# A change to a kernel

A Trainium2 kernel in raw Bass. Each change is traced through the code before it is run; then its result is given, and at the end why.

## The inputs

The reference program's inputs, by name, type and shape:

~~~text
x: float32 [4, 256, 256]
ctx_2048: float32 [4, 256, 256]
itok_BxS_13_99985: int32 [4, 256]
L0_attn_Wq: float32 [256, 256]
L0_attn_Wk: float32 [256, 256]
L0_attn_Wv: float32 [256, 256]
L0_attn_Wo: float32 [256, 256]
L0_xattn_gamma: float32 []
L0_ffn_w_up: float32 [512, 256]
L0_ffn_w_down: float32 [256, 512]
L1_attn_Wq: float32 [256, 32, 64]
L1_attn_bq: float32 [32, 64]
L1_attn_Wk: float32 [256, 8, 64]
L1_attn_bk: float32 [8, 64]
L1_attn_Wv: float32 [256, 8, 64]
L1_attn_bv: float32 [8, 64]
L1_attn_Wo: float32 [32, 64, 256]
L1_attn_bo: float32 [256]
L1_attn_sinks: float32 [32]
L1_ffn_gate_w: float32 [32, 256]
L1_ffn_Wg: float32 [32, 256, 96]
L1_ffn_Wu: float32 [32, 256, 96]
L1_ffn_Wd: float32 [32, 96, 256]
L1_ffn_cWg: float32 [16, 256, 128]
L1_ffn_cWu: float32 [16, 256, 128]
L1_ffn_cWd: float32 [16, 128, 256]
~~~

## The kernel

This version passes the check below. Parts that the changes do not touch are left out, as marked.

~~~python
import numpy as np
import concourse.bass as bass
from concourse import mybir
from contextlib import ExitStack
F32 = mybir.dt.float32
F32R = mybir.dt.float32r
BF16 = mybir.dt.bfloat16
U32 = mybir.dt.uint32
ALU = mybir.AluOpType
ACT = mybir.ActivationFunctionType
AX = mybir.AxisListType
B, S, D = 4, 256, 256
P = 128
NT = B * S // P
KD = D // P
H0, DK0 = 16, 16
HX, DX = 8, 32
I0 = 512
H1, HKV, D1 = 32, 8, 64
NQ1, NKV1 = H1 * D1, HKV * D1
NE, INTER = 32, 96
NC, CINTER = 16, 128
TOPK = 4
# ... lines 24 to 27 left out
INV_SQRT32 = float(np.float32(1.0) / np.sqrt(np.float32(32.0)))
MAGIC = 12582912.0
def need(eng, sem, value):
    if not (isinstance(value, int) and value <= 0):
        eng.wait_ge(sem, value)
def hold(eng, passed):
    eng.sem_inc(passed, 1)
class Chain:
    def __init__(self, eng, sem):
        self.eng, self.sem, self.n = eng, sem, 0
# ... lines 38 to 41 left out
class Store:
    def __init__(self, nc, stack, passing=True):
        self.nc, self.stack, self.passing = nc, stack, passing
    def sb(self, name, shape, dt=F32):
        return self.stack.enter_context(self.nc.sbuf_tensor(name, shape, dt))
    def ps(self, name, shape, dt=F32):
        return self.stack.enter_context(self.nc.psum_tensor(name, shape, dt))
    spent = []
    def sem(self, name):
        sem = self.nc.alloc_semaphore(name)
        if self.passing:
            Store.spent.append(sem)
        return sem
def recycle(nc):
    nc.clear_and_free_semaphores(Store.spent)
    Store.spent.clear()
    nc.all_engine_barrier()
def spread(pool, KM, keys, heads):
    shape = [P, KM.shape[1], S]
    return pool.tensor_tensor(KM, keys.unsqueeze(1).to_broadcast(shape),
                              heads.unsqueeze(2).to_broadcast(shape), ALU.mult)
def attention(nc, consts, name, units, stage_q, stage_k, stage_v, out_of, *, width, pairs, mask=None, causal=False,
              scale=1.0, sinks_of=None):
    NB = units // 2
    with ExitStack() as stack:
        st = Store(nc, stack)
        nq = 2 if pairs else 1
        Qs = st.sb(name + "_Qs", [P, 2, nq, S])
        nk = 2 if pairs else 4
        KM = st.sb(name + "_KM", [P, 2, nk, S])
        Vs = st.sb(name + "_Vs", [P, 2, 2, 64 if pairs else 128])
        Sm = st.sb(name + "_Sm", [P, 2, 4, S])
        Pr = st.sb(name + "_Pr", [P, 4, 4, S])
        PT = st.sb(name + "_PT", [P, 2, 4, 2, P])
        mx = st.sb(name + "_mx", [P, 4, 4])
        nm = st.sb(name + "_nm", [P, 4, 4])
        den = st.sb(name + "_den", [P, 4, 4])
        rd = st.sb(name + "_rd", [P, 4, 4])
        sk = st.sb(name + "_sk", [P, 4, 4])
        es = st.sb(name + "_es", [P, 4, 4])
        psS = st.ps(name + "_psS", [P, 2, 4, S])
        psT = st.ps(name + "_psT", [P, 4, 2, P])
        psO = st.ps(name + "_psO", [P, 2, 512])
# ... lines 85 to 88 left out
        scored = st.sem(name + "_scored")
        maxed = st.sem(name + "_maxed")
        shifted = st.sem(name + "_shifted")
        expd = st.sem(name + "_expd")
        summed = st.sem(name + "_summed")
        recip = st.sem(name + "_recip")
        normed = st.sem(name + "_normed")
        turned = st.sem(name + "_turned")
        copied_a = st.sem(name + "_copied_a")
        copied_v = st.sem(name + "_copied_v")
        mixed = st.sem(name + "_mixed")
        passed_p = st.sem(name + "_passed_p")
        passed_v = st.sem(name + "_passed_v")
        stored = st.sem(name + "_stored")
        ident = consts["ident"]
        block = stack.enter_context(nc.Block())
# ... lines 105 to 121 left out
        def _(pool):
            pool.memset(Vs[:], 0.0).then_inc(cleared, 1)
            for w in range(2):
                stage_k(pool, KM[:, w], w, w, 0).then_inc(staged_k, 1)
            def norm(k, u):
                pool.wait_ge(recip, k + 1)
                p = Pr[:, u % 4, :, 0:keys(u)]
                pool.tensor_tensor(p, p, rd[:, u % 4, :].unsqueeze(2).to_broadcast([P, 4, keys(u)]),
                                   ALU.mult).then_inc(normed, 1)
            def rounds(I, last_round):
                for u in range(4):
                    k = 4 * I + u
                    if u % 2 == 1 and not last_round:
                        pool.wait_ge(scored, k + 1)
# ... lines 136 to 144 left out
        def _(pe):
            def body(k, u, I):
                if current(I):
# ... lines 148 to 157 left out
                    last.then_inc(scored, 1)
                if lags(k, u, I, 3) and (current(I) or u < 3):
                    v = (u - 3) % 4
                    pe.wait_ge(normed, k - 2)
# ... lines 162 to 167 left out
                    last.then_inc(turned, 1)
                if lags(k, u, I, 4):
                    v = u
                    pe.wait_ge(copied_a, k - 3)
                    pe.wait_ge(copied_v, k - 3)
# ... lines 173 to 185 left out
                    last.then_inc(mixed, 1)
            over_steps(pe, body)
        @block.scalar
        def _(act):
            def body(k, u, I):
                if lags(k, u, I, 3) and (current(I) or u < 3):
                    v = (u - 3) % 4
                    act.wait_ge(turned, k - 2)
                    need(act, mixed, k - 4)
                    n = keys(v) // P
                    nc.scalar.activation(PT[:, v % 2, 0:2, 0:n, :], psT[:, 0:2, 0:n, :],
                                         ACT.Copy).then_inc(copied_a, 1)
                if u % 2 == 0 and lags(k, u, I, 2) and (current(I) or u < 2):
# ... lines 199 to 202 left out
                    stage_v(Vs[:, r], 2 * I + u // 2 - 1, r, I - r).then_inc(staged_v, 1)
                if current(I):
                    act.wait_ge(shifted, k + 1)
                    need(act, turned, k - 3)
                    n = keys(u)
                    for h in range(4):
                        src = Sm[:, u % 2, h, 0:n] if mask is not None else psS[:, u % 2, h, 0:n]
                        last = nc.scalar.activation(Pr[:, u, h, 0:n], src, ACT.Exp,
                                                    bias=nm[:, u, h:h + 1], scale=scale,
                                                    accum_out=den[:, u, h:h + 1])
                    if sinks_of is not None:
                        last = nc.scalar.activation(es[:, u, :], sk[:, u, :], ACT.Exp)
                    last.then_inc(expd, 1)
            over_steps(act, body)
        @block.vector
        def _(dve):
            for w in range(2):
                stage_q(Qs[:, w], w, w, 0).then_inc(staged_q, 1)
            def body(k, u, I):
                if current(I):
                    dve.wait_ge(scored, k + 1)
                    hold(dve, passed_v)
                    n = keys(u)
                    if mask is not None:
                        for h in range(4):
                            last = nc.vector.tensor_tensor_reduce(
                                out=Sm[:, u % 2, h, 0:n], in0=psS[:, u % 2, h, 0:n],
                                in1=mask[:, u % 2, 0:n], scale=1.0, scalar=-3.0e38, op0=ALU.add,
                                op1=ALU.max, accum_out=mx[:, u, h:h + 1])
                    else:
                        last = nc.vector.tensor_reduce(mx[:, u, :], psS[:, u % 2, :, :], AX.X, ALU.max)
                    last.then_inc(maxed, 1)
                before = lags(k, u, I, 1) and (current(I) or u < 1)
                v = (u - 1) % 4
                if before:
                    dve.wait_ge(expd, k)
                    if sinks_of is not None:
                        nc.vector.tensor_tensor(den[:, v, :], den[:, v, :], es[:, v, :],
                                                ALU.add).then_inc(summed, 1)
                if current(I):
                    dve.wait_ge(maxed, (2 * k if sinks_of else k) + 1)
                    if sinks_of is None:
                        nc.vector.tensor_scalar(nm[:, u, :], mx[:, u, :], -scale, None,
                                                ALU.mult).then_inc(shifted, 1)
                    else:
                        sinks, negs = sinks_of(2 * I + u // 2, u // 2, I)
                        nc.vector.scalar_tensor_tensor(out=nm[:, u, :], in0=mx[:, u, :], scalar=-1.0,
                                                       in1=negs, op0=ALU.mult,
                                                       op1=ALU.min).then_inc(maxed, 1)
                if before:
                    if sinks_of is not None:
                        dve.wait_ge(summed, k)
                    nc.vector.reciprocal(rd[:, v, :], den[:, v, :]).then_inc(recip, 1)
                if current(I) and sinks_of is not None:
                    dve.wait_ge(maxed, 2 * k + 2)
                    nc.vector.tensor_tensor(sk[:, u, :], nm[:, u, :], sinks, ALU.add).then_inc(shifted, 1)
                if lags(k, u, I, 3) and (current(I) or u < 3):
                    v = (u - 3) % 4
                    dve.wait_ge(turned, k - 2)
                    need(dve, mixed, k - 4)
                    n = keys(v) // P
                    nc.vector.tensor_copy(PT[:, v % 2, 2:4, 0:n, :],
                                          psT[:, 2:4, 0:n, :]).then_inc(copied_v, 1)
                if lags(k, u, I, 4):
                    v = u
                    dve.wait_ge(mixed, k - 3)
                    src = psO[:, v % 2, 0:2 * P].rearrange("p (j q) -> p j q", j=2) if pairs else psO[:, v % 2, 0:P]
                    w = 2 * I - 2 + u // 2
                    nc.vector.tensor_copy(out_of(w, v % 2), src).then_inc(stored, 1)
# ... lines 272 to 277 stand in the diff
        self.R = st.sb(name + "_R", [P, NT, D])
        self.stats = st.sb(name + "_stats", [P, NT, 6])
        self.mv = st.sb(name + "_mv", [P, NT, 2])
        self.std = st.sb(name + "_std", [P, NT])
        self.rstd = st.sb(name + "_rstd", [P, NT])
        self.eps = consts["eps"]
        self.has_var = st.sem(name + "_has_var")
        self.has_std = st.sem(name + "_has_std")
        self.chain_sem = st.sem(name + "_dve")
        self.normed = st.sem(name + "_normed")
    def begin(self, dve):
        self.chain = Chain(dve, self.chain_sem)
    def stat(self, t, last=None):
        self.chain.link(self.nc.vector.bn_stats(self.stats[:, t, :], self.R[:, t, :]))
        done = self.nc.vector.bn_aggr(self.mv[:, t, :], self.stats[:, t, :])
        if t == NT - 1 if last is None else last:
            done.then_inc(self.has_var, 1)
    def stats_of(self, tiles):
        for t in tiles:
            done = self.nc.vector.bn_stats(self.stats[:, t, :], self.R[:, t, :])
        self.chain.link(done)
        for t in tiles:
            done = self.nc.vector.bn_aggr(self.mv[:, t, :], self.stats[:, t, :])
        done.then_inc(self.has_var, 1)
    def root(self, act):
        act.wait_ge(self.has_var, 1)
        self.nc.scalar.activation(self.std[:, :], self.mv[:, :, 1], ACT.Sqrt,
                                  bias=self.eps[:, 0:1]).then_inc(self.has_std, 1)
    def apply(self, dve, out):
        dve.wait_ge(self.has_std, 1)
        self.chain.link(self.nc.vector.reciprocal(self.rstd[:, :], self.std[:, :]))
        for t in range(NT):
            self.nc.vector.tensor_scalar(out[:, t, :], self.R[:, t, :], self.mv[:, t, 0:1],
                                         self.rstd[:, t:t + 1], ALU.subtract,
                                         ALU.mult).then_inc(self.normed, 1)
def staggered(stages):
    for time in range(NT + len(stages) - 1):
        for s in reversed(range(len(stages))):
            if 0 <= time - s < NT and stages[s] is not None:
                stages[s](time - s)
class Ternary:
    def __init__(self, st):
        self.TU = st.sb("TU", [P, KD, I0], BF16)
        self.TD = st.sb("TD", [P, I0 // P, D], BF16)
        self.scale = st.sb("w_scale", [P, 2])
def project_0(nc, c, XT, W0, QT, KT, V, WU, WD, ternary, loads):
    with ExitStack() as stack:
        st = Store(nc, stack)
        ps = st.ps("p0_ps", [P, 8, 512])
# ... lines 327 to 339 left out
        block = stack.enter_context(nc.Block())
# ... lines 341 to 365 left out
        def _(dve):
            flat = [WU.rearrange("p k n -> p (k n)"), WD.rearrange("p k n -> p (k n)")]
            dve.wait_ge(loads["consts"], 16)
            for i, (a, half, n) in enumerate(jobs):
                dve.wait_ge(made, i + 1)
                need(dve, roped, i - 1)
                for sw, T, table in ((0, T1, c["cos0"]), (1, T2, c["sin0"])):
                    nc.vector.tensor_tensor(
                        T[:, i % 2, :].rearrange("p (b s) -> p b s", b=2),
                        ps[:, 2 * (i % 2) + sw, :].rearrange("p (b s) -> p b s", b=2),
                        table.unsqueeze(1).to_broadcast([P, 2, S]), ALU.mult).then_inc(rot, 1)
# ... lines 377 to 395 left out
        def _(pool):
            for i, (a, half, n) in enumerate(jobs):
                pool.wait_ge(rot, 2 * (i + 1))
                out = (QT, KT)[a].rearrange("p (b h) s -> p b h s", h=KD)[:, 2 * n:2 * n + 2, half, :]
                pool.tensor_tensor(out, T1[:, i % 2, :].rearrange("p (b s) -> p b s", b=2),
                                   T2[:, i % 2, :].rearrange("p (b s) -> p b s", b=2),
                                   ALU.add).then_inc(roped, 1)
        @block.scalar
        def _(act):
            for t in range(NT):
                act.wait_ge(v_made, t + 1)
                out = V.rearrange("p (b g) k c -> p b g k c", g=4)[:, t // 2, :, t % 2, :]
                nc.scalar.activation(out, ps[:, 4 + t % 4, 0:D].rearrange("p (g c) -> p g c", g=4),
                                     ACT.Copy).then_inc(v_kept, 1)
def output_norm(nc, c, name, X, product, tiles_in=None):
    with ExitStack() as stack:
        st = Store(nc, stack)
        ps = st.ps(name + "_ps", [P, 4, 512])
# ... lines 414 to 416 left out
        block = stack.enter_context(nc.Block())
        @block.tensor
        def _(pe):
            for t in range(NT):
                need(pe, taken, t - 3)
                product(pe, ps[:, t % 4, 0:D], t).then_inc(made, 1)
        @block.vector
        def _(dve):
            ln.begin(dve)
            for t in range(NT):
                dve.wait_ge(made, t + 1)
                nc.vector.tensor_tensor(ln.R[:, t, :], ps[:, t % 4, 0:D], X[:, t, :],
                                        ALU.add).then_inc(taken, 1)
                dve.wait_ge(taken, t + 1)
                ln.stat(t)
            ln.apply(dve, X)
        @block.scalar
        def _(act):
            ln.root(act)
def cross_norm(nc, c, X, Y, gamma):
    with ExitStack() as stack:
        st = Store(nc, stack)
        ln = Norm(nc, c, st, "lx")
        block = stack.enter_context(nc.Block())
        @block.vector
        def _(dve):
            ln.begin(dve)
            for t in range(NT):
                last = nc.vector.scalar_tensor_tensor(
                    out=ln.R[:, t, :], in0=Y[:, t, :], scalar=gamma[:, 0:1], in1=X[:, t, :],
                    op0=ALU.mult, op1=ALU.add)
            ln.chain.link(last)
            ln.stats_of(range(NT))
            ln.apply(dve, X)
        @block.scalar
        def _(act):
            ln.root(act)
def feed_forward_0(nc, c, X, HAD, ternary, loads):
    with ExitStack() as stack:
        st = Store(nc, stack)
# ... lines 457 to 465 left out
        half = st.sb("ff_half", [P, 4, P])
# ... lines 467 to 487 left out
        ident, identb = c["ident"], c["identb"]
# ... lines 489 to 495 left out
        block = stack.enter_context(nc.Block())
# ... lines 497 to 556 left out
        def _(act):
            def keep_xt(t):
                act.wait_ge(s["xT"], t + 1)
                need(act, s["rot"], t)
                nc.scalar.activation(xt[:, :, :], psX[:, 0:D].rearrange("p (k t) -> p k t", k=KD),
                                     ACT.Copy).then_inc(s["xt"], 1)
            def round1(t):
                act.wait_ge(s["q1"], t + 1)
                need(act, s["q1T"], t)
                nc.scalar.activation(q1b[:, :], q1[:, :], ACT.Copy, bias=-MAGIC).then_inc(s["q1b"], 1)
            def keep_q1(t):
                act.wait_ge(s["q1T"], t + 1)
                need(act, s["up"], t)
                nc.scalar.activation(q1T[:, :, :], psQ[:, 0:D].rearrange("p (k t) -> p k t", k=KD),
                                     ACT.Copy).then_inc(s["q1Tc"], 1)
            def relu(t):
                act.wait_ge(s["up"], t + 1)
                nc.scalar.activation(hr[:, :], psU[:, :], ACT.Relu,
                                     scale=dq[:, 0, t:t + 1]).then_inc(s["hr"], 1)
# ... lines 576 to 578 left out
            def keep_h(t):
                act.wait_ge(s["hT"], t + 1)
                need(act, s["rot2"], t)
                nc.scalar.activation(hT[:, :, :], psH[:, :, :], ACT.Copy).then_inc(s["hTc"], 1)
            def keep_rot2(t):
                act.wait_ge(s["rot2"], t + 1)
                need(act, s["mixed"], t - 1)
                nc.scalar.activation(z[:, t % 2], psR2.rearrange("p (b n) -> p b n", b=4),
                                     ACT.Copy).then_inc(s["rot2c"], 1)
            def round2(t):
                act.wait_ge(s["q2"], t + 1)
                need(act, s["q2T"], t)
                nc.scalar.activation(q2b[:, :], q2[:, :], ACT.Copy, bias=-MAGIC).then_inc(s["q2b"], 1)
            def keep_q2(t):
                act.wait_ge(s["q2T"], t + 1)
                need(act, s["down"], t)
                nc.scalar.activation(q2T[:, :, :], psQ2[:, 0:I0].rearrange("p (k t) -> p k t", k=4),
                                     ACT.Copy).then_inc(s["q2Tc"], 1)
# ... lines 597 to 600 left out
        def _(pool):
            link = Chain(pool, s["pool"]).link
            def mix(t):
                pool.wait_ge(s["rot2c"], t + 1)
                need(pool, s["mixed"], t)
                r = t % 2
                pool.tensor_tensor(half[:, 0::2, :], z[:, r, 0::2, :], z[:, r, 1::2, :], ALU.add)
                link(pool.tensor_tensor(half[:, 1::2, :], z[:, r, 0::2, :], z[:, r, 1::2, :], ALU.subtract))
                need(pool, s["q2"], t - 1)
                pool.tensor_tensor(full[:, r, 0:2, :], half[:, 0:2, :], half[:, 2:4, :], ALU.add)
                pool.tensor_tensor(full[:, r, 2:4, :], half[:, 0:2, :], half[:, 2:4, :],
                                   ALU.subtract).then_inc(s["mixed"], 1)
            for t in range(NT):
                mix(t)
        @block.vector
        def _(dve):
            ln.begin(dve)
            link = ln.chain.link
            def quantise(jobs):
# ... lines 620 to 635 left out
                each(lambda i, t, src, out, norm, done: nc.vector.tensor_scalar(
                    out, out, -127.0, MAGIC, ALU.max, ALU.add).then_inc(s[done], 1))
            def quantise_both(time):
                jobs = []
                if 0 <= time - 6 < NT:
                    dve.wait_ge(s["mixed"], time - 5)
# ... lines 642 to 649 left out
            def take(t):
                dve.wait_ge(s["down"], t + 1)
                nc.vector.scalar_tensor_tensor(out=ln.R[:, t, :], in0=psY[:, 0:D],
                                               scalar=dq[:, 1, t:t + 1], in1=X[:, t, :],
                                               op0=ALU.mult, op1=ALU.add).then_inc(s["taken"], 1)
# ... lines 655 to 661 left out
def project_1(nc, c, X, W1, BIAS, QT, KT, V, loads):
    CH = (NQ1 + 2 * NKV1) // 512
    with ExitStack() as stack:
        st = Store(nc, stack)
# ... lines 666 to 670 left out
        ps = st.ps("p1_ps", [P, 2, 512])
        psX = st.ps("p1_psX", [P, 512])
        psT = st.ps("p1_psT", [P, 2, 2, 512])
# ... lines 674 to 680 left out
        turned = st.sem("p1_turned")
        kept = st.sem("p1_kept")
        block = stack.enter_context(nc.Block())
# ... lines 684 to 688 left out
        def _(pe):
# ... lines 690 to 696 left out
            def turn(r):
                t, ch = rotary[r]
                pe.wait_ge(roped, r + 1)
                need(pe, kept, r - 1)
                for j in range(4 if ch < 4 else 8):
                    last = nc.tensor.transpose(psT[:, r % 2, j // 4, (j % 4) * P:(j % 4 + 1) * P],
                                               qr[:, r % 2, j * P:(j + 1) * P], c["ident"][:, :])
                last.then_inc(turned, 1)
# ... lines 705 to 724 left out
        def _(act):
# ... lines 726 to 731 left out
            for r, (t, ch) in enumerate(rotary):
# ... lines 733 to 735 left out
                at = slice((t % 2) * P, (t % 2 + 1) * P)
# ... lines 737 to 790 left out
        def _(pool):
            for i, (t, ch) in enumerate(chunks):
                if (t, ch) not in seq:
                    continue
                r = seq[(t, ch)]
                pool.wait_ge(biased, i + 1)
                need(pool, roped, r - 1)
                pool.tensor_tensor(T1[:, r % 2, :].rearrange("p (h d) -> p h d", h=8),
                                   qs[:, r % 2, :].rearrange("p (h d) -> p h d", h=8),
                                   c["cos1"][:, t % 2, :].unsqueeze(1).to_broadcast([P, 8, D1]),
                                   ALU.mult).then_inc(cosd, 1)
def token_experts(nc, c, X, CT, TOK, GW, tiles, loads, rows):
    with ExitStack() as stack:
        st = Store(nc, stack)
# ... lines 805 to 818 left out
        turned = (psX, psA)
# ... lines 820 to 825 left out
        block = stack.enter_context(nc.Block())
        @block.sync
        def _(sp):
            sp.wait_ge(ln.normed, NT)
            sp.dma_start(rows.rearrange("(t p) d -> p t d", p=P), X[:]).then_inc(in_rows, 16)
            sp.wait_ge(in_rows, 16)
# ... lines 832 to 943 left out
def route(nc, c, tiles):
    with ExitStack() as stack:
        st = Store(nc, stack)
# ... lines 947 to 955 left out
        before = st.sb("ro_before", [P, P], BF16)
# ... lines 957 to 959 left out
        first = st.sb("ro_first", [P, NE])
# ... lines 961 to 976 left out
        block = stack.enter_context(nc.Block())
# ... lines 978 to 1004 left out
        def _(act):
            nc.scalar.activation(before[:, :], c["before"], ACT.Copy)
            nc.scalar.activation(ones[:, :], c["ones"], ACT.Copy).then_inc(s["bf16"], 1)
            act.wait_ge(s["shift"], 1)
            for t in range(NT):
                nc.scalar.activation(ex[:, t, :], lg[:, t, :], ACT.Exp, bias=nmx[:, t:t + 1])
        @block.gpsimd
        def _(pool):
            for k in range(TOPK):
                which = slice(k * NT, (k + 1) * NT)
                pool.wait_ge(s["located"], k + 1)
                pool.tensor_tensor(in_tile[:, which, :], in_tile[:, which, :].bitcast(F32),
                                   c["pairs"][:, which].unsqueeze(2).to_broadcast([P, NT, NTILE]),
                                   ALU.mult).then_inc(s["numbered"], 1)
        @block.vector
        def _(dve):
# ... lines 1021 to 1040 left out
            nc.vector.tensor_reduce(nmx[:, :], lg[:, :, :], AX.X, ALU.max, negate=True).then_inc(s["shift"], 1)
# ... lines 1042 to 1059 left out
            link(nc.vector.tensor_scalar(over[:, :], end[0:NTILE, :], c["pairs"][0:NTILE, 0:1], None, ALU.is_lt))
            nc.vector.tensor_reduce(owner[:, 1:2], over.rearrange("p (c g) -> p c g", g=2)[:, :, 1], AX.X, ALU.add)
            nc.vector.tensor_reduce(owner[:, 0:1], over[:, :], AX.X, ALU.add).then_inc(s["owned"], 1)
# ... lines 1063 to 1085 left out
class Weights:
    def __init__(self, st):
        self.w_in = st.sb("w_in", [P, NE * KD, 2 * INTER])
        self.c_in = st.sb("c_in", [P, NC * KD, 2 * CINTER])
        self.w_out = st.sb("w_out", [P, NE, D])
        self.c_out = st.sb("c_out", [P, NC, D])
LAG = 6
class Tiles:
    def __init__(self, st):
        self.owner = st.sb("ti_owner", [1, NTILE + 8], mybir.dt.int32)
        self.chunk = st.sb("ti_chunk", [1, NTILE + 8], mybir.dt.int32)
        self.index = st.sb("ti_index", [P, NTILE + 8, 2], U32)
        self.lg = st.sb("ti_lg", [P, NT, NE])
        self.sc = st.sb("ti_sc", [P, NT, NE])
        self.ex = st.sb("ti_ex", [P, NT, NE])
        self.sel = st.sb("ti_sel", [P, TOPK, NT, NE])
        self.weight = st.sb("ti_weight", [P, TOPK, NT])
        self.total = st.sb("ti_total", [P, NT])
def experts(nc, c, tiles, W, rows, pairs, loads):
    NB = NTILE // 4
    with ExitStack() as stack:
        st = Store(nc, stack)
# ... lines 1108 to 1127 left out
        block = stack.enter_context(nc.Block())
# ... lines 1129 to 1142 left out
        def _(pool):
# ... lines 1144 to 1146 left out
            def aim(n, K, J):
# ... lines 1148 to 1151 left out
                pool.tensor_copy(index[:, 2 * n:2 * n + 2, :],
                                 tiles.index[:, bass.ds(K + 2 * n, 2), :]).then_inc(s["aimed"], 1)
# ... lines 1154 to 1246 left out
        def _(act):
            def body(k, u, I):
                now = lagging(k, u, I, 0)
                if now:
                    act.wait_ge(s["xturned"], k + 1)
                    need(act, s["hidden"], k - 1)
                    nc.scalar.activation(xt[:, u % 2], psX[:, u % 2, 0:D].rearrange("p (k t) -> p k t", k=KD),
                                         ACT.Copy).then_inc(s["xcopied"], 1)
# ... lines 1255 to 1263 left out
                if three:
# ... lines 1265 to 1267 left out
                    nc.scalar.activation(y[:, v, :], psD[:, v % 2, 0:D], ACT.Copy).then_inc(s["ycopied"], 1)
            run(act, body, 3, peeled=2)
        @block.vector
        def _(dve):
            dve.wait_ge(s["padded"], 1)
            def body(k, u, I):
                one = lagging(k, u, I, 1)
                if one:
# ... lines 1276 to 1280 left out
                    nc.vector.scalar_tensor_tensor(out=a[:, v % 2, 1, :],
                                                   in0=psG[:, v % 2, 2 * INTER + CINTER:2 * (INTER + CINTER)],
                                                   scalar=SMALL_SCALE, in1=sg[:, v % 2, INTER:],
                                                   op0=ALU.mult, op1=ALU.mult).then_inc(s["acted"], 1)
# ... lines 1285 to 1300 left out
def combine(nc, c, X, tiles, pairs, out):
    with ExitStack() as stack:
        st = Store(nc, stack)
# ... lines 1304 to 1314 left out
        block = stack.enter_context(nc.Block())
        @block.sync
        def _(sp):
            for t in range(0, NT):
                sp.dma_start(G[:, t], view[t]).then_inc(came[t], 16)
            for n in range(2):
                sp.wait_ge(ln.normed, 4 * n + 4)
                sp.dma_start(out[4 * n:4 * n + 4].rearrange("t p d -> p t d"),
                             Z[:, 4 * n:4 * n + 4, :]).then_inc(written, 16)
            sp.wait_ge(written, 32)
        @block.scalar
        def _(act):
            for t in by_pool:
                act.wait_ge(came[t], 16)
                for k in range(TOPK):
                    last = nc.scalar.activation(G[:, t, k, :], G[:, t, k, :], ACT.Copy,
                                                scale=tiles.weight[:, k, t:t + 1])
                last.then_inc(scaled, 1)
            ln.root(act)
        @block.gpsimd
        def _(pool):
            link = Chain(pool, order).link
            for n, t in enumerate(by_pool):
                pool.wait_ge(scaled, n + 1)
                for k in range(TOPK):
                    last = pool.tensor_tensor(ln.R[:, t, :], X[:, t, :] if k == 0 else ln.R[:, t, :],
                                              G[:, t, k, :], ALU.add)
                    if k < TOPK - 1:
                        link(last)
                last.then_inc(summed, 1)
# ... lines 1345 to 1364 left out
def decoder(nc, x, xT, ctx, ctxT, tok, w0, wo0, gamma, wu, wd, had, w1, bias1, wo1, bo1, sinks, gate,
            w_in, w_out, c_in, c_out, table, out):
    stack = ExitStack()
    with stack:
        Store.spent.clear()
        top = Store(nc, stack, passing=False)
        X = top.sb("X", [P, NT, D])
        TB = top.sb("table", [P, sum(TABLE.values())])
        identb = top.sb("identb", [P, P], BF16)
        CT = top.sb("CT", [P, B, KD, D])
        TOK = top.sb("TOK", [P, NT], mybir.dt.int32)
        GM = top.sb("GM", [P, 1])
        loads = {n: top.sem("load_" + n) for n in (
            "x", "xT0", "xT1", "w0q", "w0k", "w0v", "consts", "ctx", "ctxT", "tok", "gamma", "wo0", "wff", "had", "w1",
            "bias1", "wo1", "sinks", "bo1", "gate", "w_in", "c_in", "w_out", "c_out")}
        rows = nc.dram_tensor("rows", (NT * P, D), F32, kind="Internal").ap()
        pairs = nc.dram_tensor("pairs", (TOPK * NT * P, D), F32, kind="Internal").ap()
        c, at = {}, 0
        for n, width in TABLE.items():
# ... lines 1384 to 1395 left out
        SK = ea.sb("SK", [P, H1])
        WO1 = W1.rearrange("p k n -> p (k n)")[:, 0:2 * HKV * D].rearrange("p (v o) -> p v o", o=D)
        with ExitStack() as layer0:
            l0 = Store(nc, layer0)
            CTX = l0.sb("CTX", [P, NT, D])
# ... lines 1401 to 1405 left out
            with ExitStack() as attn0:
# ... lines 1407 to 1410 left out
                KT = a0.sb("KT", [P, B * KD, S])
                V = a0.sb("V", [P, 16, 2, 64])
                AT = a0.sb("AT", [P, 16, S])
                with nc.Block() as block:
                    @block.sync
                    def _(sp):
                        xTs = xT.rearrange("(k p) s -> p k s", p=P)
                        for n in range(2):
                            sp.dma_start(XT[:, :, n * 512:(n + 1) * 512],
                                         xTs[:, :, n * 512:(n + 1) * 512]).then_inc(loads["xT%d" % n], 16)
                        sp.dma_start(TB[:], table).then_inc(loads["consts"], 16)
                        sp.dma_start(X[:], x.rearrange("t p d -> p t d")).then_inc(loads["x"], 16)
                        sp.dma_start(WO0[:], wo0.rearrange("g p o -> p g o")).then_inc(loads["wo0"], 16)
                        sp.dma_start(WU[:], wu.rearrange("(k p) o -> p k o", p=P)).then_inc(loads["wff"], 16)
                        sp.dma_start(WD[:], wd.rearrange("(k p) o -> p k o", p=P)).then_inc(loads["wff"], 16)
                        sp.dma_start(HAD[:], had.rearrange("(k p) o -> p k o", p=P)).then_inc(loads["had"], 16)
                    @block.scalar
                    def _(act):
                        for n, m in (("q", slice(0, 2)), ("k", slice(2, 4)), ("v", slice(4, 5))):
                            act.dma_start(W0[:, m], w0[m].rearrange("m (k p) o -> p m k o", p=P)
                                          ).then_inc(loads["w0" + n], 16)
                        act.dma_start(CTX[:], ctx.rearrange("t p d -> p t d")).then_inc(loads["ctx"], 16)
                        act.dma_start(CT[:], ctxT.rearrange("b (k p) s -> p (b k) s", p=P)).then_inc(loads["ctxT"], 16)
                        act.dma_start(TOK[:], tok).then_inc(loads["tok"], 16)
                        act.dma_start(GM[:], gamma.to_broadcast([P, 1])).then_inc(loads["gamma"], 16)
                        act.dma_start(W1[:], w1.rearrange("(k p) o -> p k o", p=P)).then_inc(loads["w1"], 16)
                        act.dma_start(SK[:], sinks.to_broadcast([P, H1])).then_inc(loads["sinks"], 16)
                        act.dma_start(BO1[:], bo1.to_broadcast([P, D])).then_inc(loads["bo1"], 16)
                project_0(nc, c, XT, W0, QT, KT, V, WU, WD, ternary, loads)
                def stage_q0(Qs, w, r, I):
                    return nc.vector.tensor_copy(Qs[:, 0, :], QT[:, I, :])
                def stage_k0(pool, KM, w, r, I):
                    return spread(pool, KM, KT[:, I, :], c["hm"][:, 4 * r:4 * r + 4])
                def stage_v0(Vs, w, r, I):
                    return nc.scalar.activation(
                        Vs.rearrange("p k (h d) -> p k h d", h=4)[:, :, :, 0:DK0],
                        V[:, w, :, :].rearrange("p k (h d) -> p k h d", h=4), ACT.Copy)
                attention(nc, c, "a0", 16, stage_q0, stage_k0, stage_v0,
                          lambda w, half: AT[:, w, half * P:(half + 1) * P], width=32, pairs=False,
                          mask=c["causal"], causal=True, scale=0.25)
                def product0(pe, out, t):
                    if t == 0:
                        pe.wait_ge(loads["wo0"], 16)
                    for g in range(4):
                        last = nc.tensor.matmul(out, AT[:, (t // 2) * 4 + g, (t % 2) * P:(t % 2 + 1) * P],
                                                WO0[:, g, :], start=(g == 0), stop=(g == 3))
                    return last
                with nc.Block() as block:
                    @block.vector
                    def _(dve):
                        dve.wait_ge(loads["x"], 16)
                        nc.vector.tensor_copy(identb[:], c["ident"])
                output_norm(nc, c, "o0", X, product0)
# ... lines 1464 to 1482 stand in the diff
                        dve.wait_ge(loads["gamma"], 16)
                cross_norm(nc, c, X, Y, GM)
            feed_forward_0(nc, c, X, HAD, ternary, loads)
        recycle(nc)
        with ExitStack() as layer1:
            l1 = Store(nc, layer1)
            NSK = l1.sb("NSK", [P, H1])
            QT1 = l1.sb("QT1", [P, 32, 2, S])
            KT1 = l1.sb("KT1", [P, 32, S])
            V1 = l1.sb("V1", [P, 32, 2, D1])
            with ExitStack() as proj1:
                BIAS = Store(nc, proj1).sb("BIAS", [P, NQ1 + 2 * NKV1])
                with nc.Block() as block:
                    @block.sync
                    def _(sp):
                        sp.dma_start(BIAS[:], bias1.to_broadcast([P, NQ1 + 2 * NKV1])).then_inc(loads["bias1"], 16)
                project_1(nc, c, X, W1, BIAS, QT1, KT1, V1, loads)
            with nc.Block() as block:
                @block.sync
                def _(sp):
                    sp.dma_start(WO1, wo1.rearrange("(v p) o -> p v o", p=P)).then_inc(loads["wo1"], 16)
                @block.vector
# ... lines 1505 to 1522 stand in the diff
                    dve.wait_ge(loads["bo1"], 16)
                    for t in range(NT):
                        nc.vector.tensor_tensor(X[:, t, :], X[:, t, :], BO1[:], ALU.add)
            def product1(pe, out, t):
                if t == 0:
                    pe.wait_ge(loads["wo1"], 16)
                for i in range(2 * HKV):
                    last = nc.tensor.matmul(
                        out, QT1[:, (i // 2) * B + t // 2, i % 2, (t % 2) * P:(t % 2 + 1) * P],
                        WO1[:, i, :], start=(i == 0), stop=(i == 2 * HKV - 1))
                return last
            output_norm(nc, c, "o1", X, product1)
        early.close()
        tiles = Tiles(top)
        with ExitStack() as moe:
            m = Store(nc, moe)
            W = Weights(m)
            GW = m.sb("GW", [P, KD, NE])
            with nc.Block() as block:
                @block.sync
                def _(sp):
                    sp.dma_start(GW[:], gate.rearrange("(k p) e -> p k e", p=P)).then_inc(loads["gate"], 16)
                    sp.dma_start(W.w_in[:], w_in).then_inc(loads["w_in"], 16)
                    sp.dma_start(W.c_in[:], c_in).then_inc(loads["c_in"], 16)
                    sp.dma_start(W.w_out[0:INTER], w_out).then_inc(loads["w_out"], 16)
                    sp.dma_start(W.c_out[:], c_out).then_inc(loads["c_out"], 16)
            token_experts(nc, c, X, CT, TOK, GW, tiles, loads, rows)
            route(nc, c, tiles)
            experts(nc, c, tiles, W, rows, pairs, loads)
        combine(nc, c, X, tiles, pairs, out)
def constants():
# ... lines 1554 to 1556 left out
    ang0 = np.outer(np.arange(S, dtype=f), inv0).astype(f)
    row = (part % DK0) // 2
    sign = np.where(part % 2 == 0, -1.0, 1.0).astype(f)[:, None]
    inv1 = f(1.0) / f(150000.0) ** (np.arange(D1 // 2, dtype=f) * f(2.0) / f(D1))
    ang1 = (np.arange(S, dtype=f)[:, None] * inv1[None, :]).astype(f)
    scale1 = f(D1 ** (-0.25))
    cos1 = np.repeat(np.cos(ang1), 2, axis=-1) * scale1
    sin1 = np.repeat(np.sin(ang1), 2, axis=-1) * np.tile(np.array([-1, 1], f), D1 // 2) * scale1
    q, k = np.arange(S)[:, None], np.arange(S)[None, :]
    halves = lambda m: m.reshape(2, P, -1).transpose(1, 0, 2).reshape(P, -1)
    values = dict(
        ident=np.eye(P), ones=np.ones((P, P)), hm=part[:, None] // DK0 == np.arange(8),
        hx=part[:, None] // DX == np.arange(4), pm=part[:, None] // D1 == np.arange(2),
        slots=np.tile(np.arange(P), (P, 1)), before=part[:, None] < part,
        pairs=np.arange(TOPK * NT) * P + part[:, None] + 1,
        past=2 * TOPK * NT * P + 1 + part[:, None], cos0=np.cos(ang0).T[row], sin0=np.sin(ang0).T[row] * sign,
        causal=halves(np.where(k <= q, 0.0, -1e30)), window=halves(np.where(abs(q - k) <= 128, 0.0, -1e30)),
# ... lines 1574 to 1579 left out
def arrays_of(inputs):
    g = {n: np.asarray(a) for n, a in inputs.items()}
    x, ctx = g["x"], g["ctx_2048"]
# ... lines 1583 to 1589 left out
    return dict(
        x=x.reshape(NT, P, D), xT=x.reshape(B * S, D).T, ctx=ctx.reshape(NT, P, D),
        ctxT=ctx.transpose(0, 2, 1), tok=g["itok_BxS_13_99985"].reshape(NT, P).T,
# ... lines 1593 to 1598 left out
        sinks=g["L1_attn_sinks"].reshape(1, H1), gate=g["L1_ffn_gate_w"].T,
# ... lines 1600 to 1616 left out
~~~

## The check

Each version is built for the chip and then run in the instruction-level simulator with its race detector on. The run must end, and the outputs must be finite and agree with the reference within bounds. A version can fail by a data race, a semaphore race, a deadlock, NaN or inf, wrong values, a read of memory that it has not written, or a refusal by the build. The simulator fills memory that was never written with NaN and refuses most reads of bytes that still belong to an earlier tile.

## Change 1, to the kernel above

~~~diff
--- before.py
+++ after.py
@@ -272,6 +272,175 @@
                 if u % 2 == 1 and not (isinstance(I, int) and I >= NB - 1):
                     stage_q(Qs[:, u // 2], 2 * I + 2 + u // 2, u // 2, I + 1).then_inc(staged_q, 1)
             over_steps(dve, body)
+class Heads:
+    def __init__(self, groups, rows, q, k, v, out, merged):
+        self.groups, self.rows, self.q, self.k, self.v, self.out, self.merged = groups, rows, q, k, v, out, merged
+def head_attention(nc, c, name, heads, *, mask=None, scale=1.0, sinks=None, new_sinks=()):
+    slots = 2 * heads.groups
+    R = heads.rows
+    LT = 3
+    with ExitStack() as stack:
+        st = Store(nc, stack)
+        Sm = st.sb(name + "_Sm", [P, 2, 4, S + 1]) if mask is not None else None
+        width = S + 1 if sinks is not None else S
+        Pr = st.sb(name + "_Pr", [P, 4, 4, width])
+        PT = st.sb(name + "_PT", [P, 2, 2048])
+        nm = st.sb(name + "_nm", [P, 2, 4])
+        mx = st.sb(name + "_mx", [P, 2, 4])
+        den = st.sb(name + "_den", [P, 2, 4])
+        rd = st.sb(name + "_rd", [P, 2, 4])
+        psS = st.ps(name + "_psS", [P, 4, 2, S])
+        psT = st.ps(name + "_psT", [P, 2, 2, S])
+        psO = st.ps(name + "_psO", [P, 2, 512])
+        scored = st.sem(name + "_scored")
+        maxed = st.sem(name + "_maxed")
+        shifted = st.sem(name + "_shifted")
+        sunk = st.sem(name + "_sunk")
+        expd = st.sem(name + "_expd")
+        recip = st.sem(name + "_recip")
+        normed = st.sem(name + "_normed")
+        turned = st.sem(name + "_turned")
+        copied_a = st.sem(name + "_copied_a")
+        copied_v = st.sem(name + "_copied_v")
+        mixed = st.sem(name + "_mixed")
+        stored = st.sem(name + "_stored")
+        block = stack.enter_context(nc.Block())
+        def turned_to(g, n):
+            if heads.merged:
+                kept = PT[:, g % 2, :].rearrange("p (h k j q) -> p h k j q", h=2, k=2, j=2)
+                return kept[:, n % 2, :, n // 2, :]
+            return PT[:, g % 2, :].rearrange("p (h k q) -> p h k q", h=4, k=2)[:, n]
+        @block.tensor
+        def _(pe):
+            def score(t):
+                if mask is not None:
+                    need(pe, maxed, 4 * (t - 1))
+                else:
+                    need(pe, expd, 4 * (t - 1))
+                g = t // 2
+                for qt in range(2):
+                    for u in range(2):
+                        n = 2 * (t % 2) + u
+                        last = nc.tensor.matmul(psS[:, 2 * (t % 2) + u, qt, :], heads.q(g, n, qt), heads.k(g, n),
+                                                start=True, stop=True, skip_group_check=True)
+                last.then_inc(scored, 1)
+            def turn(t):
+                pe.wait_ge(normed, t + 1)
+                for u in range(2):
+                    if u == 0:
+                        need(pe, copied_a, t)
+                    else:
+                        need(pe, copied_v, t)
+                    for qt in range(2):
+                        for kt in range(2):
+                            last = nc.tensor.transpose(psT[:, u, kt, qt * P:(qt + 1) * P],
+                                                       Pr[:, t % 4, 2 * u + qt, kt * P:(kt + 1) * P], c["ident"])
+                    last.then_inc(turned, 1)
+            def mix(g):
+                pe.wait_ge(copied_a, 2 * g + 2)
+                pe.wait_ge(copied_v, 2 * g + 2)
+                need(pe, stored, g - 1)
+                if heads.merged:
+                    kept = PT[:, g % 2, :].rearrange("p (h k n) -> p h k n", h=2, k=2)
+                    for kt in range(2):
+                        for h in range(2):
+                            last = nc.tensor.matmul(psO[h * R:(h + 1) * R, g % 2, :], heads.v(g, h, kt),
+                                                    kept[:, h, kt, :], start=(kt == 0), stop=(kt == 1))
+                else:
+                    for kt in range(2):
+                        for n in range(4):
+                            last = nc.tensor.matmul(psO[n * R:(n + 1) * R, g % 2, 0:S], heads.v(g, n, kt),
+                                                    turned_to(g, n)[:, kt, :], start=(kt == 0), stop=(kt == 1))
+                last.then_inc(mixed, 1)
+            for t in range(slots + LT + 2):
+                if t < slots:
+                    score(t)
+                if 0 <= t - LT < slots:
+                    turn(t - LT)
+                if (t - LT - 2) >= 0 and (t - LT) % 2 == 0:
+                    mix((t - LT - 2) // 2)
+        @block.vector
+        def _(dve):
+            def peak(t):
+                dve.wait_ge(scored, t + 1)
+                if mask is not None:
+                    need(dve, expd, 4 * (t - 1))
+                    for n in range(4):
+                        first = sinks(t // 2, 2 * (t % 2) + n // 2, 1) if sinks is not None else 3.0e38
+                        nc.vector.tensor_tensor_reduce(
+                            out=Sm[:, t % 2, n, 0:S], in0=psS[:, 2 * (t % 2) + n // 2, n % 2, :],
+                            in1=mask[:, n % 2, :], scale=-scale, scalar=first, op0=ALU.add, op1=ALU.min,
+                            accum_out=nm[:, t % 2, n:n + 1]).then_inc(maxed, 1)
+                else:
+                    need(dve, expd, 4 * (t - 1))
+                    nc.vector.tensor_reduce(
+                        mx[:, t % 2, :], psS[:, 2 * (t % 2):2 * (t % 2) + 2, :, :].rearrange("p u t k -> p (u t) k"),
+                        AX.X, ALU.max).then_inc(shifted, 1)
+                    dve.wait_ge(shifted, t + 1)
+                    nc.vector.tensor_scalar(nm[:, t % 2, :], mx[:, t % 2, :], -scale, None,
+                                            ALU.mult).then_inc(maxed, 4)
+            def invert(t):
+                dve.wait_ge(expd, 4 * t + 4)
+                need(dve, normed, t - 1)
+                nc.vector.reciprocal(rd[:, t % 2, :], den[:, t % 2, :]).then_inc(recip, 1)
+            def keep(t):
+                dve.wait_ge(turned, 2 * t + 2)
+                need(dve, mixed, t // 2 - 1)
+                nc.vector.tensor_copy(turned_to(t // 2, 2 * (t % 2) + 1), psT[:, 1, :, :]).then_inc(copied_v, 1)
+            def store(g):
+                dve.wait_ge(mixed, g + 1)
+                nc.vector.tensor_copy(heads.out(g), psO[:, g % 2, 0:512 if heads.merged else S]).then_inc(stored, 1)
+            for t in range(slots + LT + 2):
+                if t < slots:
+                    peak(t)
+                if 0 <= t - 1 < slots:
+                    invert(t - 1)
+                if 0 <= t - LT < slots:
+                    keep(t - LT)
+                if (t - LT - 2) >= 0 and (t - LT) % 2 == 0:
+                    store((t - LT - 2) // 2)
+        @block.scalar
+        def _(act):
+            def exps(t):
+                need(act, turned, 2 * (t - 3))
+                need(act, recip, t - 1)
+                if sinks is not None:
+                    act.wait_ge(sunk, sum(1 for s in new_sinks if s <= t))
+                for n in range(4):
+                    act.wait_ge(maxed, 4 * t + n + 1)
+                    src = Sm[:, t % 2, n, 0:width] if mask is not None else psS[:, 2 * (t % 2) + n // 2, n % 2, :]
+                    nc.scalar.activation(Pr[:, t % 4, n, :], src, ACT.Exp, bias=nm[:, t % 2, n:n + 1],
+                                         scale=scale if mask is None else -1.0,
+                                         accum_out=den[:, t % 2, n:n + 1]).then_inc(expd, 1)
+            def keep(t):
+                act.wait_ge(turned, 2 * t + 1)
+                need(act, mixed, t // 2 - 1)
+                nc.scalar.activation(turned_to(t // 2, 2 * (t % 2)), psT[:, 0, :, :],
+                                     ACT.Copy).then_inc(copied_a, 1)
+            for t in range(slots + LT):
+                if t < slots:
+                    exps(t)
+                if 0 <= t - LT < slots:
+                    keep(t - LT)
+        @block.gpsimd
+        def _(pool):
+            def sink(t):
+                need(pool, expd, 4 * (t - 1))
+                first = sinks(t // 2, 2 * (t % 2), 2)
+                pool.tensor_copy(Sm[:, t % 2, :, S].rearrange("p (u t) -> p u t", u=2),
+                                 first.unsqueeze(2).to_broadcast([P, 2, 2])).then_inc(sunk, 1)
+            def norm(t):
+                pool.wait_ge(recip, t + 1)
+                p = Pr[:, t % 4, :, 0:S]
+                pool.tensor_tensor(p, p, rd[:, t % 2, :].unsqueeze(2).to_broadcast([P, 4, S]),
+                                   ALU.mult).then_inc(normed, 1)
+            for s in new_sinks:
+                if s < 2:
+                    sink(s)
+            for t in range(slots):
+                if t + 2 in new_sinks:
+                    sink(t + 2)
+                norm(t)
 class Norm:
     def __init__(self, nc, consts, st, name):
         self.nc = nc
@@ -1464,19 +1633,16 @@
             with ExitStack() as attnx:
                 ax = Store(nc, attnx)
                 Y = ax.sb("Y", [P, NT, D])
-                def stage_qx(Qs, w, r, I):
-                    return nc.vector.tensor_copy(Qs[:, 0, :], X[:, w, :])
-                def stage_kx(pool, KM, w, r, I):
-                    if isinstance(w, int) and w == 0:
-                        pool.wait_ge(loads["ctx"], 16)
-                    return spread(pool, KM, CTX[:, w, :], c["hx"])
-                def stage_vx(Vs, w, r, I):
-                    if isinstance(w, int) and w == 0:
-                        nc.scalar.wait_ge(loads["ctxT"], 16)
-                    return nc.scalar.activation(Vs, CT[:, I, :, r * P:(r + 1) * P], ACT.Copy)
-                attention(nc, c, "ax", 8, stage_qx, stage_kx, stage_vx,
-                          lambda w, half: Y[:, w, half * P:(half + 1) * P], width=32, pairs=False,
-                          scale=INV_SQRT32)
+                with nc.Block() as block:
+                    @block.tensor
+                    def _(pe):
+                        pe.wait_ge(loads["ctx"], 16)
+                        pe.wait_ge(loads["ctxT"], 16)
+                head_attention(nc, c, "ax", Heads(
+                    8, DX, lambda g, n, qt: X[n * DX:(n + 1) * DX, g, qt * P:(qt + 1) * P],
+                    lambda g, n: CTX[n * DX:(n + 1) * DX, g, :],
+                    lambda g, n, kt: CT[:, g // 2, kt, (g % 2) * P + n * DX:(g % 2) * P + (n + 1) * DX],
+                    lambda g: Y[:, g, :], merged=False), scale=INV_SQRT32)
                 with nc.Block() as block:
                     @block.vector
                     def _(dve):
@@ -1505,18 +1671,15 @@
                 def _(dve):
                     dve.wait_ge(loads["sinks"], 16)
                     nc.vector.tensor_scalar(NSK[:], SK[:], -1.0, None, ALU.mult)
-            def stage_q1(Qs, w, r, I):
-                return nc.vector.tensor_copy(Qs, QT1[:, w, :, :])
-            def stage_k1(pool, KM, w, r, I):
-                return spread(pool, KM, KT1[:, w, :], c["pm"])
-            def stage_v1(Vs, w, r, I):
-                return nc.scalar.activation(Vs, V1[:, w, :, :], ACT.Copy)
-            def sinks_of(w, r, I):
-                at = bass.ds((I // 2) * 4, 4)
-                return SK[:, at], NSK[:, at]
-            attention(nc, c, "a1", 32, stage_q1, stage_k1, stage_v1,
-                      lambda w, half: QT1[:, w, :, half * P:(half + 1) * P], width=64, pairs=True,
-                      mask=c["window"], sinks_of=sinks_of)
+            def sinks_of(g, n, count):
+                first = (g // B) * 4 + n
+                return NSK[:, first:first + count]
+            head_attention(nc, c, "a1", Heads(
+                32, D1, lambda g, n, qt: QT1[(n % 2) * D1:(n % 2 + 1) * D1, g, n // 2, qt * P:(qt + 1) * P],
+                lambda g, n: KT1[(n % 2) * D1:(n % 2 + 1) * D1, g, :], lambda g, h, kt: V1[:, g, kt, :],
+                lambda g: QT1[:, g, :, :].rearrange("p j s -> p (j s)"), merged=True),
+                mask=c["window"], sinks=sinks_of,
+                new_sinks=[2 * B * kv + j for kv in range(HKV) for j in range(2)])
             with nc.Block() as block:
                 @block.vector
                 def _(dve):
~~~

### Trace

1. Diff, in order.
 - Adds `Heads` and `head_attention`. SBUF: `Sm`, `Pr`, `PT`, `nm`, `mx`, `den`, `rd`. PSUM: `psS`, `psT`, `psO`. Twelve semaphores.
 - Its PE program has score, turn and mix. DVE has peak, invert, keep and store. ACT has exps and keep. Pool has sink and norm.
 - "ax" loses its three stage functions with their waits on `ctx` and `ctxT`, and gains a tensor-only block plus direct slices of `X`, `CTX` and `CT`.
 - "a1" loses its staging and uses slices of `QT1`, `KT1`, `V1` and `NSK`, with 16 entries in `new_sinks`.

2. Space. `psS` is 4·2·256·4 = 8192 bytes (4 banks), `psT` 4096 (2), `psO` 4096 (2): exactly 8 banks. In a1, the new `Sm` 8224 + `Pr` 16448 + `PT` 16384 = 41056 bytes, plus 128 of small tiles. The old large buffers took 4096 + 4096 + 1024 + 8192 + 16384 + 8192 = 41984. In ax, 32768 replaces 45056. SBUF does not grow at either peak.

3. Removed waits. The ctx wait sat on Pool and the ctxT wait on ACT. Now only PE reads `CTX` and `CT` here, and `pe.wait_ge(loads["ctx"], 16)` and the ctxT wait precede the score program on the same engine. `NSK` is written by DVE in the preceding block, after the sinks wait. Both loads are ordered before their readers.

4. Operands of score. For ax, n = 2·(t%2)+u, so K = 32 starts at partitions 0, 32, 64, 96. The Trainium skill (TensorE tiling) permits all four starts. Could two row tiles hit one bank, which the PSUM page calls a collision? The bank index is `2 * (t % 2) + u` = n, so bank n only ever sees row tile n. In a1 bank n sees row half n%2. The two `qt` matmuls share a bank and a row tile, use disjoint columns and do not accumulate. No collision.

5. Operands of mix. In ax the output is `psO[n*32:(n+1)*32, g%2, 0:256]`, with four accumulation groups open over kt. Would a later start clear an earlier group's bits? The zero region is bank × quadrant by the skill's PSUM page, and each n has its own quadrant. In a1, h=0 covers quadrants 0-1, h=1 covers 2-3, and 512 fp32 columns fill exactly one bank. The sums survive.

6. Layout. Turn writes `psT[:, u, kt, qt*P..]` from `Pr[:, t%4, 2u+qt, kt*P..]`, giving keys by queries. Unmerged, ACT fills PT head 0 or 2 and DVE head 1 or 3. Merged, n maps to h=n%2, j=n//2, agreeing with q's `(n % 2) * D1` and `n // 2`. The rhs (j q) has 512 columns and lands in `QT1[:, g, :, :]` as (j s). `product1` reads block i = 2·kv+j with 128 rows, so the head number is 4kv+2j+half, which equals the sink index `(g // B) * 4 + n`. For ax, V is `CT[:, g//2, kt, (g%2)*P + n*32..]`, the old unit w = 2I+r.

7. Sink arithmetic. With scale 1, Sm = −(score+mask), and nm is the minimum with −sink as start. Exp uses scale −1 and bias nm, giving exp(score − max). Column S holds −sink, giving exp(sink − max), summed into `den`. A masked entry becomes exp(−1e30) = 0. This relies on `scale` multiplying the sum of in0 and in1; passing code used only 1.0 there, so that and the pointer form of `scalar` stay residual risk.

8. Sink schedule. new_sinks = 0,1,8,9,…,56,57. t=0: sunk≥1; t=1..7: sunk≥2; t=8: ≥3. At Pool trip t=6, sink(8) waits expd≥28, which is the end of exps(6), the last reader of buffer 0. exps(6) needs nothing from norm(6), so this closes no cycle. Peak writes only 0:S, so column S persists for slots 2 to 7. Every column is written before it is read.

9. Score and exp buffers. score(t) reuses banks read at t−2. Masked, maxed≥4(t−1) covers peak(t−2). Unmasked, expd≥4(t−1) covers exps(t−2), and the reduce precedes it through maxed. For t=5, expd≥16 means exps(3) ended. DVE and ACT never read one psS bank together, since exps waits maxed. `then_inc(maxed, 4)` reaches 4t+4 once per trip, satisfying waits 4t+1 to 4t+4 only after that trip's nm. The skill's overview lists compute increments of 1, while a value argument is ordinary for `then_inc`; nothing printed makes the build refuse 4, so some doubt stays.

10. Remaining reuse. den[t%2]: recip≥t−1 covers invert(t−2). rd: normed≥t−1 covers norm(t−2). Pr[t%4]: turned≥2(t−3) covers turn(t−4). nm and Sm: expd≥4(t−1). mx→nm on DVE has the `shifted` wait, which the VectorE page demands for a read after write on one engine. psT[u]: copied_a or copied_v ≥t, with separate banks for ACT and DVE. PT[g%2]: mixed≥g−1 covers mix(g−2). psO: stored≥g−1 covers store(g−2). Each closes.

11. `heads.out(g)` overwrites `QT1[:, g]` in a1. Score for g ran at trips 2g and 2g+1, mix(g) at 2g+5, and store waits mixed≥g+1. TensorE matmuls complete in program order, so the old queries are finished with.

12. Deadlock. Trip 5 on PE: score(5) needs exps(3), itself needing only turned≥0. turn(2) needs norm(2), whose invert ran at DVE trip 3, and copied≥2 from the keeps at trip 4. mix(0) needs copied 2 and 2. ACT trip 5: exps(5) needs turned≥4, turn(1) at PE trip 4, and maxed from peak(5). DVE trip 5: peak(5) needs score(5), invert(4) needs exps(4), keep(2) needs turn(2), store(0) needs mix(0). No arrow points forward. Last trips in ax: slots=16, turn(15) at 18, mix(7) and store(7) at 19, nothing at 20. In a1 mix(31) comes at 67 of 69 trips. All groups are stored.

13. Semaphores each have one incrementing engine. Fewer are allocated than before, and `recycle` still follows the earlier stage.

14. Forecast. No ordering, layout or count fault was found. The riskiest new access is Pool's write of `Sm[:, t % 2, :, S]`, closed by `need(pool, expd, 4 * (t - 1))` and by ACT's `sunk` wait. Residual doubt lies in builder acceptance and in the scale of the reduce, so a pass is expected.

Verdict before the run: it passes the check (chance of passing: 78 in 100).

### Result

The version passed the check. It also gave the right result on a Trainium2 chip.

## Why change 1 passed

A near version deadlocked:

~~~text
DeadlockException: Deadlock detected!
simulate(): machine quiescent with 18 timeline(s) still parked — deadlock:
  core 0 I-4328: parked on SemWait { wait: SyncWait { sync_type: semaphore, id: 139, ant_name: Some("a1_normed"), wait_mode: sem_ge_imm, wait_value: Some(2), wait_reg: None }, receive_overhead_ns: 12 }
  core 0 I-5558: parked on SemWait { wait: SyncWait { sync_type: semaphore, id: 137, ant_name: Some("a1_expd"), wait_mode: sem_ge_imm, wait_value: Some(8), wait_reg: None }, receive_overhead_ns: 7 }
[cut]
~~~

From that version to this one:

~~~diff
--- before.py
+++ after.py
@@ -406,5 +406,5 @@
                 need(act, recip, t - 1)
                 if sinks is not None:
-                    act.wait_ge(sunk, 1 + sum(1 for s in new_sinks if s <= t))
+                    act.wait_ge(sunk, sum(1 for s in new_sinks if s <= t))
                 for n in range(4):
                     act.wait_ge(maxed, 4 * t + n + 1)
~~~

The place most easily broken is the count on `sunk` in a1. Pool issues sink(0) and sink(1) up front. The next sink, sink(8), comes only at Pool trip 6, behind norm(0) to norm(5). So `sunk` stands at 2 until ACT has supplied those norms through `expd` and `recip`.

`act.wait_ge(sunk, sum(1 for s in new_sinks if s <= t))` asks for 1 at t=0, 2 at t=1 to 7, and 3 at t=8. Each value counts only the sinks listed for that slot or an earlier one. sink(8) waits for `expd` 28, which exps(6) supplies, so no cycle forms.

The near version asked for one more. At t=0 the value 2 is met. At t=1 it asks for 3, so exps(1) stops with `expd` at 4. The message fits. The wait for `a1_expd` 8 is likely DVE's invert(1), `dve.wait_ge(expd, 4 * t + 4)`. The wait for `a1_normed` 2 is likely PE's turn(1). norm(1) would then lack `recip` 2, and sink(8) stands behind it on Pool. The printed part of the message does not show the `sunk` wait itself; that link comes from the code.

The deciding rule also comes from the code: a wait may not need an increment that its own queue's progress past that wait must first release. The chip run of this version was right; the near version on a chip is not run.

The trace in hindsight. Step 8 decided it: the list of `new_sinks`, the `sunk` values 1, 2 and 3, and sink(8) at Pool trip 6 waiting on `expd` 28 all recount correctly. Step 12 leaves the `sunk` wait to step 8, and its words that exps(3) needs "only turned≥0" are too narrow: exps(3) also waits for `recip` 2, from invert(1) at DVE trip 2, and for `maxed` up to 16, from peak(3) at DVE trip 3. Both come from earlier trips than 5, so its conclusion stands. 

The result settles the doubts of steps 7 and 9: the build accepts `then_inc(maxed, 4)`, and the reduce with `scale=-scale` and a pointer start gives right values, in the simulator and on the chip. No step of the trace rested on left-out lines.

To carry over. Where one engine fills a reused column only for listed slots, tabulate the wait value against the increments issued by that slot, and check that the next increment is not queued behind work that the waiting instruction must release.
